# A change to a kernel

A Trainium2 kernel in raw Bass. Each change is traced through the code before it is run; then its result is given, and at the end why.

## The inputs

The reference program's inputs, by name, type and shape:

~~~text
x: float32 [128, 64, 384]
adj: float32 [128, 64, 64]
L0_gnn_W_left: float32 [2, 384, 384]
L0_gnn_W_right: float32 [2, 384, 384]
L0_gnn_W_lin: float32 [2, 384, 384]
L0_gnn_b_lin: float32 [2, 384]
L0_gnn_ln_a: float32 [2, 384]
L0_gnn_ln_b: float32 [2, 384]
L1_gnn_Wl: float32 [2, 384, 384]
L1_gnn_bl: float32 [2, 384]
L1_gnn_Ws: float32 [2, 384, 384]
L1_gnn_bs: float32 [2, 384]
L1_gnn_Wr: float32 [2, 384, 384]
L1_gnn_br: float32 [2, 384]
L1_gnn_ln_w: float32 [2, 384]
L1_gnn_ln_b: float32 [2, 384]
~~~

## The kernel

This version passes the check below. Parts that the changes do not touch are left out, as marked.

~~~python
import numpy as np
import concourse.bass as bass
from concourse import mybir
from contextlib import ExitStack
F32 = mybir.dt.float32
F32R = mybir.dt.float32r
ALU = mybir.AluOpType
ACT = mybir.ActivationFunctionType
AX = mybir.AxisListType
GRAPHS, NODES, D = 128, 64, 384
LAYERS = 2
P = 128
KC = D // P
GT = 4
GROUPS = GRAPHS * NODES // (GT * P)
PAIR = 2
STEPS = GROUPS // PAIR
INST = LAYERS * PAIR
# ... lines 19 to 34 left out
        for which, steps in (("body", (body, body)), ("last", (body, last))):
# ... lines 36 to 45 left out
        return self.done(name, step) + CREDIT
    def free(self, name, step):
        which = "last" if isinstance(step, int) and step == STEPS - 1 else "body"
        return (step + 1) * self.jobs + self.need[which, name]
def following(k):
    return divmod((k + 1) % INST, PAIR)
def as_f32(ap):
    return ap.bitcast(F32)
def flat(ap):
    return ap.rearrange("p t i -> p (t i)")
def identity(pool, ident, zeroed, made):
    pool.memset(ident[:, :], 0.0).then_inc(zeroed, 1)
    pool.wait_ge(zeroed, 1)
    pool.affine_select(out=ident[:, :], in_=ident[:, :], compare_op=ALU.not_equal, fill=1.0, base=0,
                       pattern=[[-1, P]], channel_multiplier=1).then_inc(made, 1)
class Core:
    def __init__(self, nc, ctx, next_weights):
        def sb(name, shape, dt=F32):
            return ctx.enter_context(nc.sbuf_tensor("core_" + name, shape, dt))
        def sem(name):
            return ctx.enter_context(nc.semaphore("core_" + name))
        self.ident = sb("ident", [P, P])
        self.W = [[[sb(f"w{l}{m}{s}", [P, KC, D], F32R) for s in range(2)] for m in range(3)] for l in range(LAYERS)]
        self.X = [sb(f"x{g}", [P, GT, D]) for g in range(PAIR)]
        self.O = [sb(f"o{g}", [P, GT, D]) for g in range(PAIR)]
        self.A = [sb(f"a{g}", [P, GT, P]) for g in range(PAIR)]
        self.bank = [ctx.enter_context(nc.psum_tensor(f"core_bank{i}", [P, 512], F32)) for i in range(RING)]
        self.upair = ctx.enter_context(nc.psum_tensor("core_u", [P, PAIR, 512], F32))
        self.ubank = [self.upair[:, i] for i in range(PAIR)]
        self.next_mats = [(next_weights[m][l], l, m) for l in range(LAYERS) for m in range(3)]
        self.next_w_in = [sem(f"next_w_in{m}") for m in range(len(self.next_mats))]
        self.next_w_hi, self.next_w_lo = sem("next_w_hi"), sem("next_w_lo")
        self.next_x_in, self.next_a_in = sem("next_x_in"), sem("next_a_in")
        self.stored = [sem(f"stored{g}") for g in range(PAIR)]
        self.all_stored = (STEPS + 1) * 16
def network0(nc, core, x, x_t, adj, adj_t, w_left, w_right, w_lin_t, b_lin, ln_a, ln_b, mid, out):
    LEAD = 2
    BLOCK = 32
    def plan():
        order = []
        for k in range(INST):
            l, g = divmod(k, PAIR)
            pl, pg = divmod((k - 1) % INST, PAIR)
            order += [("N", l, g, i) for i in range(LEAD)]
            order += [("C", pl, pg, t) for t in range(GT)]
            order += [("N", l, g, i) for i in range(LEAD, 2 * KC)]
            order += [("H", l, g, t) for t in range(GT)]
        return order
    jobs = Plan(plan(), plan(), [], skips=[("N", *divmod(k, PAIR), 0) for k in range(INST)])
    def combined(it, l, g):
        return it + (l * PAIR + g == INST - 1)
    SLOTS = 4
    ctx = ExitStack()
    with ctx:
        def sb(name, shape, dt=F32):
            return ctx.enter_context(nc.sbuf_tensor("n0_" + name, shape, dt))
        def sem(name):
            return ctx.enter_context(nc.semaphore("n0_" + name))
        ident, W, X, O, A, bank, ubank = core.ident, core.W, core.X, core.O, core.A, core.bank, core.ubank
        bias, gain, beta = (sb(n, [P, LAYERS, D]) for n in ("bias", "gain", "beta"))
        AT = [sb(f"at{g}", [P, GT, P]) for g in range(PAIR)]
        F = sb("f", [P, KC, GT * P])
        SM = [sb(f"sm{g}", [P, GT, 2, P]) for g in range(PAIR)]
        HT = [[sb(f"ht{g}{s}", [P, KC, GT * P], F32R) for s in range(2)] for g in range(PAIR)]
        N = [sb(f"n{s}", [P, KC, 2, GT * P], F32R) for s in range(2)]
        HB = sb("hb", [P, SLOTS, D])
        HL = [sb(f"hl{s}", [P, GT, HLW], F32R) for s in range(2)]
        UM = [sb(f"um{k}", [P, 2, 2, P]) for k in range(2)]
        E = sb("e", [P, GT, P])
        PR = [sb(f"p{s}", [P, GT, P], F32R) for s in range(2)]
        half, mhalf = sb("half", [P, GT]), sb("mhalf", [P, GT])
        ST, MV = sb("st", [P, GT, 6]), sb("mv", [P, GT, 2])
        WS, SD, FC = sb("ws", [P, GT]), sb("sd", [P, GT]), sb("fc", [P, GT])
        ST2, MV2, VE = sb("st2", [P, GT, 6]), sb("mv2", [P, GT, 2]), sb("ve", [P, GT])
        RS, NB = ([sb(f"{n}{g}", [P, GT]) for g in range(PAIR)] for n in ("rs", "nb"))
        scratch, scratch2 = sb("scratch", [P, 8]), sb("scratch2", [P, 4, GT])
# ... lines 122 to 128 stand in the diff
        x_in, a_in, x_free, a_free = ([sem(f"{n}{g}") for g in range(PAIR)] for n in ("x_in", "a_in", "x_free", "a_free"))
        xt_in, xt_lo = [sem(f"xt_in{c}") for c in range(KC)], sem("xt_lo")
        stored = core.stored
        ht_hi, n_hi = sem("ht_hi"), sem("n_hi")
        y_out, xb_in, xt_made, t_lo = sem("y_out"), sem("xb_in"), sem("xt_made"), sem("t_lo")
        u_full, u_masked, u_added = sem("u_full"), sem("u_masked"), sem("u_added")
        e_done, p_done, p_hi, p_lo = sem("e_done"), sem("p_done"), sem("p_hi"), sem("p_lo")
        hl_hi, hl_lo = sem("hl_hi"), sem("hl_lo")
        var_ready, sd_ready, o_ready, var2_ready, rs_ready, nb_ready, o_out = (
            sem(n) for n in ("var_ready", "sd_ready", "o_ready", "var2_ready", "rs_ready", "nb_ready", "o_out"))
        v_done = sem("v_done")
        w_in = [[sem(f"w_in{m}{k}") for k in range(KC)] for m in range(len(stage))]
        c_in, w_hi, w_lo, zeroed, made = (sem(n) for n in ("c_in", "w_hi", "w_lo", "zeroed", "made"))
        MADE = 6
        xg = x.rearrange("(g t p) d -> g p t d", p=P, t=GT)
        og = out.rearrange("(g t p) d -> g p t d", p=P, t=GT)
        yg = mid.rearrange("(g t p) d -> g p t d", p=P, t=GT)
        ybg = mid.rearrange("(g r i) (c q j) -> g q i c r j", r=GT * P // BLOCK, i=BLOCK, q=P // BLOCK, j=BLOCK)
        ag = adj.rearrange("(g t q) j i -> g q j t i", q=2, t=GT)
        atg = adj_t.rearrange("(g t q) i j -> g q i t j", q=2, t=GT)
        LEFT, RIGHT, LIN = range(3)
# ... lines 150 to 160 stand in the diff
        def _(sp):
            def weight(m, k):
                sp.dma_start(stage[m][:, k], mats[m][0][k * P:(k + 1) * P]).then_inc(w_in[m][k], 16)
            def next_weight(i):
                sp.dma_start(raw[(i + 2) % RAW][:, :, :], core.next_mats[i][0].rearrange("(k p) h -> p k h", p=P)).then_inc(core.next_w_in[i], 16)
            def blocks(dst, src, sem):
                for q in range(2):
                    own = slice(q * NODES, (q + 1) * NODES)
                    sp.dma_start(dst[own, :, own], src[q]).then_inc(sem, 16)
            def load_x_t(step, g, c):
                sp.dma_start(F[:, c], x_t[step * PAIR + g][:, c]).then_inc(xt_in[c], 16)
            def load_x(step, g):
                sp.dma_start(X[g][:, :, :], xg[step * PAIR + g]).then_inc(x_in[g], 16)
            def store(step, g):
                sp.wait_ge(o_out, step * PAIR + g + 1)
                sp.dma_start(og[step * PAIR + g], O[g][:, :, :]).then_inc(stored[g], 16)
            for k in range(KC):
                load_x_t(0, 0, k)
                weight(0, k)
            for m in range(1, HEAD_MATS):
                for k in range(KC):
                    weight(m, k)
            sp.wait_ge(made, MADE)
            blocks(A[0], ag[0], a_in[0])
            blocks(AT[0], atg[0], a_in[0])
            for c in range(KC):
                sp.wait_ge(xt_lo, c + 1)
                load_x_t(0, 1, c)
            for l in range(LAYERS):
                for dst, src in ((bias, b_lin), (gain, ln_a), (beta, ln_b)):
                    sp.dma_start(dst[:, l], src[l].partition_broadcast(P)).then_inc(c_in, 16)
            for m in range(HEAD_MATS, len(mats)):
                for k in range(KC):
                    weight(m, k)
            blocks(A[1], ag[1], a_in[1])
            blocks(AT[1], atg[1], a_in[1])
            for g in range(PAIR):
                load_x(0, g)
            for i in range(2):
                sp.wait_ge(w_lo, (i + 3) * KC)
                next_weight(i)
            def turn(it, g):
# ... lines 203 to 209 stand in the diff
                sp.wait_ge(a_free[1], it + 1)
                blocks(A[1], ag[(it + 1) * PAIR + 1], a_in[1])
                turn(it, 0)
                turn(it, 1)
                sp.wait_ge(p_done, it * (2 * INST) + 2 * INST)
                blocks(AT[0], atg[(it + 1) * PAIR], a_in[0])
                for c in range(KC):
                    sp.wait_ge(t_lo, (it * PAIR + 1) * KC + c + 1)
                    load_x_t(it + 1, 0, c)
                for c in range(KC):
                    sp.wait_ge(xt_lo, (it * PAIR + 2) * KC + c + 1)
                    load_x_t(it + 1, 1, c)
                sp.wait_ge(x_free[0], it + 1)
                load_x(it + 1, 0)
                sp.wait_ge(p_done, it * (2 * INST) + 2 * INST + 2)
                blocks(AT[1], atg[(it + 1) * PAIR + 1], a_in[1])
                store(it, 0)
                sp.wait_ge(x_free[1], it + 1)
                load_x(it + 1, 1)
                store(it, 1)
            with sp.Fori(0, STEPS - 1, 1) as it:
                step(it)
            sp.wait_ge(a_free[0], STEPS)
            blocks(A[0], atg[0], core.next_a_in)
            for g in range(PAIR):
                turn(STEPS - 1, g)
            sp.wait_ge(xt_made, STEPS * PAIR * KC)
            for i in range(2, RAW):
                next_weight(i)
            for i in range(RAW, len(core.next_mats)):
                sp.wait_ge(core.next_w_lo, i - RAW + 1)
                next_weight(i)
            sp.wait_ge(x_free[0], STEPS)
            sp.wait_ge(stored[0], 2 * 16)
            sp.dma_start(X[0][:, :, :], og[0]).then_inc(core.next_x_in, 16)
            store(STEPS - 1, 0)
        @block.tensor
        def _(pe):
            pe.wait_ge(made, 1)
            for _ in range(WARM):
                pe.transpose(ubank[0][:, 0:P], ident[:, :], ident[:, :])
            pe.wait_ge(bank_full, jobs.ahead)
            def start(name, it):
                pe.wait_ge(drained, jobs.free(name, it))
                return bank[jobs.bank_of[name]]
            def weight_ready(l, g, kind, k=KC - 1):
                if g == 0:
                    pe.wait_ge(w_lo, (l * HEAD_MATS + kind) * KC + k + 1)
            def project_scores(it, l, g, i, absent=0):
                side, c = i // KC, i % KC
                ps = start(("N", l, g, i), it)
                for k in range(KC):
                    if i == 0:
                        if l == 0:
                            pe.wait_ge(xt_lo, (it * PAIR + g) * KC + k + 1)
                        else:
                            pe.wait_ge(t_lo, (it * PAIR + g) * KC + k + 1)
                    if c == 0:
                        weight_ready(l, g, side, k)
                    for j, (a, b) in enumerate(TERMS):
                        last = pe.matmul(ps[:, :], lhsT=W[l][side][a][:, k, c * P:(c + 1) * P],
                                         rhs=HT[g][b][:, k, :], start=(k == 0 and j == 0), stop=(k == KC - 1 and j == 2))
                last.then_inc(bank_full, 1 + absent)
            def scores(it, l, g):
                n = it * INST + (l * PAIR + g)
                pe.wait_ge(drained, jobs.drained(("N", l, g, 2 * KC - 1), it))
                for k in range(2):
                    pe.wait_ge(u_masked, n * 2 + (k + 1))
                    for t in range(2):
                        cols = slice((2 * k + t) * P, (2 * k + t + 1) * P)
                        for c in range(KC):
                            for j, (a, b) in enumerate(TERMS):
                                last = pe.matmul(ubank[k][:, t * 2 * P:(t + 1) * 2 * P], lhsT=HT[g][a][:, c, cols],
                                                 rhs=N[b][:, c, :, cols], start=(c == 0 and j == 0), stop=(c == KC - 1 and j == 2))
                    last.then_inc(u_full, 1)
            def project(it, l, g, t, absent=0):
                ps = start(("H", l, g, t), it)
                if t == 0:
                    weight_ready(l, g, LIN)
                for c in range(KC):
                    for j, (a, b) in enumerate(TERMS):
                        last = pe.matmul(ps[:, 0:D], lhsT=HT[g][a][:, c, t * P:(t + 1) * P],
                                         rhs=W[l][2][b][:, c, :], start=(c == 0 and j == 0), stop=(c == KC - 1 and j == 2))
                last.then_inc(bank_full, 1 + absent)
            def combine(it, l, g):
                n = it * INST + (l * PAIR + g)
                for t in range(GT):
                    ps = start(("C", l, g, t), combined(it, l, g))
                    pe.wait_ge(p_lo, n * 2 + (t // 2 + 1 + 2))
                    pe.wait_ge(hl_lo, n * GT + (t + 1 + SLOTS))
                    for j, (a, b) in enumerate(TERMS):
                        last = pe.matmul(ps[:, 0:HLW], lhsT=PR[a][:, t, :], rhs=HL[b][:, t, :], start=(j == 0), stop=(j == 2))
                    last.then_inc(bank_full, 1)
            def body(it, first=False, last=False):
                for k in range(INST):
                    l, g = divmod(k, PAIR)
                    none_before = first and k == 0
                    for i in range(LEAD):
                        project_scores(it, l, g, i, GT if none_before and i == LEAD - 1 else 0)
                    if not none_before:
                        combine(it if k else it - 1, *divmod((k - 1) % INST, PAIR))
                    for i in range(LEAD, 2 * KC):
                        project_scores(it, l, g, i)
                    project(it, l, g, 0)
                    project(it, l, g, 1)
                    scores(it, l, g)
                    project(it, l, g, 2)
                    project(it, l, g, 3, LEAD if last and k == INST - 1 else 0)
            body(0, first=True)
            with pe.Fori(1, STEPS - 1, 1) as it:
                body(it)
            body(STEPS - 1, last=True)
            combine(STEPS - 1, LAYERS - 1, PAIR - 1)
        @block.scalar
        def _(act):
            def split_weight(m, k):
                _, l, kind = mats[m]
                act.wait_ge(w_in[m][k], 16)
                act.activation(W[l][kind][0][:, k, :], stage[m][:, k], ACT.Copy).then_inc(w_hi, 1)
            def next_weight(i):
                _, l, m = core.next_mats[i]
                last_use = ("N", l, 1, (m + 1) * KC - 1) if m < LIN else ("H", l, 1, GT - 1)
                act.wait_ge(bank_full, jobs.done(last_use, STEPS - 1))
                act.wait_ge(core.next_w_in[i], 16)
                act.activation(W[l][m][0][:, :, :], raw[(i + 2) % RAW][:, :, :], ACT.Copy).then_inc(core.next_w_hi, 1)
            def split_x(it, g, c):
                if not (isinstance(it, int) and it == 0):
                    act.wait_ge(bank_full, jobs.done(("H", LAYERS - 1, g, GT - 1), it - 1))
                act.wait_ge(xt_in[c], (it * PAIR + g + 1) * 16)
                act.activation(HT[g][0][:, c, :], F[:, c, :], ACT.Copy).then_inc(ht_hi, 1)
            def split_t(it, l, g):
                act.wait_ge(bank_full, jobs.done(("H", l - 1, g, GT - 1), it))
                for c in range(KC):
                    act.wait_ge(xt_made, (it * PAIR + g) * KC + c + 1)
                    act.activation(HT[g][0][:, c, :], F[:, c, :], ACT.Relu).then_inc(ht_hi, 1)
            def split_n(it, l, g, which):
                for i in which:
# ... lines 347 to 355 stand in the diff
                n = it * INST + (l * PAIR + g)
                for k in range(2):
                    act.wait_ge(p_done, n * 2 + (k + 1 + 2))
                    act.activation(PR[0][:, 2 * k:2 * k + 2, :], E[:, 2 * k:2 * k + 2, :], ACT.Copy).then_inc(p_hi, 1)
            def split_h(it, l, g, t):
                act.wait_ge(drained, jobs.drained(("H", l, g, t), it))
                act.activation(HL[0][:, t, 0:D], HB[:, t % SLOTS, :], ACT.Copy).then_inc(hl_hi, 1)
            def normalise(it, g):
                act.wait_ge(nb_ready, it * PAIR + (g + 1))
                for t in range(GT):
                    ins = act.activation(O[g][:, t, :], O[g][:, t, :], ACT.Identity, bias=NB[g][:, t:t + 1], scale=RS[g][:, t:t + 1])
                ins.then_inc(o_out, 1)
            def body(it, first=False, last=False):
                for k in range(INST):
                    l, g = divmod(k, PAIR)
                    nl, ng = following(k)
                    if k == 0:
                        for c in range(KC):
                            split_x(it, ng, c)
                    split_n(it, l, g, range(0, LEAD))
                    if k == INST - 1 and not last:
                        for c in range(KC):
                            split_x(it + 1, ng, c)
# ... lines 379 to 395 stand in the diff
                    if k == 0 and first:
                        for m in range(HEAD_MATS, len(mats)):
                            for c in range(KC):
                                split_weight(m, c)
                    if last and k >= PAIR:
                        next_weight(4 * (k - PAIR))
                        next_weight(4 * (k - PAIR) + 1)
            for c in range(KC):
                split_x(0, 0, c)
                split_weight(0, c)
            for m in range(1, HEAD_MATS):
                for c in range(KC):
                    split_weight(m, c)
            body(0, first=True)
            with act.Fori(1, STEPS - 1, 1) as it:
                body(it)
            body(STEPS - 1, last=True)
            normalise(STEPS - 1, 0)
        @block.gpsimd
        def _(pool):
            identity(pool, ident, zeroed, made)
            for g in range(PAIR):
                pool.memset(A[g][:, :, :], 0.0).then_inc(made, 1)
                pool.memset(AT[g][:, :, :], 0.0).then_inc(made, 1)
            pool.memset(half[:, :], 0.5).then_inc(p_done, 2)
            pool.memset(scratch2[:, :, :], 0.0).then_inc(u_added, 2)
            pool.memset(mhalf[:, :], -0.5).then_inc(made, 1)
            pool.wait_ge(made, MADE)
            pool.memset(as_f32(HL[1][:, :, D:HLW]), 0.0).then_inc(p_lo, 2)
            pool.memset(as_f32(HL[0][:, :, D:HLW]), 1.0).then_inc(hl_lo, SLOTS)
            def next_weight(i):
                _, l, m = core.next_mats[i]
                pool.wait_ge(core.next_w_hi, i + 1)
                pool.tensor_tensor(W[l][m][1][:, :, :], raw[(i + 2) % RAW][:, :, :],
                                   as_f32(W[l][m][0][:, :, :]), ALU.subtract).then_inc(core.next_w_lo, 1)
            def carry_wait(k):
                pool.tensor_tensor(scratch2[:, k, :], half[:, :], half[:, :], ALU.mult)
            def split_x(it, g, c):
                pool.wait_ge(ht_hi, (it * INST + g) * KC + (c + 1))
                pool.tensor_tensor(HT[g][1][:, c, :], F[:, c, :], as_f32(HT[g][0][:, c, :]), ALU.subtract).then_inc(xt_lo, 1)
            def masks(it, g):
                first = isinstance(it, int) and it == 0 and g == 0
                if not first:
                    pool.wait_ge(u_masked, it * (2 * INST) + (2 * (PAIR + g + 1 - INST) + 2))
                pool.wait_ge(a_in[g], (it + 1) * 64)
                carry_wait(g)
                pool.affine_select(out=SM[g][:, :, 1, :], in_=A[g][:, :, :], compare_op=ALU.is_gt, fill=0.0, base=0,
                                   pattern=[[0, GT], [1, P]], channel_multiplier=-1)
                pool.affine_select(out=SM[g][:, :, 0, :], in_=AT[g][:, :, :], compare_op=ALU.is_ge, fill=0.0, base=0,
                                   pattern=[[0, GT], [-1, P]], channel_multiplier=1).then_inc(a_free[g], 1)
            def add_scores(it, l, g):
                n = it * INST + (l * PAIR + g)
                pool.wait_ge(p_lo, n * 2 + 2)
                for k in range(2):
                    pool.wait_ge(u_masked, n * 2 + (k + 1 + 2))
                    pool.tensor_tensor(E[:, 2 * k:2 * k + 2, :], UM[k][:, :, 0, :], UM[k][:, :, 1, :], ALU.add).then_inc(u_added, 1)
            def mask_exp(it, l, g):
                n = it * INST + (l * PAIR + g)
                for k in range(2):
                    pool.wait_ge(e_done, n * 2 + (k + 1))
                    pool.tensor_tensor(E[:, 2 * k:2 * k + 2, :], E[:, 2 * k:2 * k + 2, :], AT[g][:, 2 * k:2 * k + 2, :],
                                       ALU.mult).then_inc(p_done, 1)
            def split_p(it, l, g):
                n = it * INST + (l * PAIR + g)
                for k in range(2):
                    pool.wait_ge(p_hi, n * 2 + (k + 1))
                    pool.tensor_tensor(PR[1][:, 2 * k:2 * k + 2, :], E[:, 2 * k:2 * k + 2, :],
                                       as_f32(PR[0][:, 2 * k:2 * k + 2, :]), ALU.subtract).then_inc(p_lo, 1)
            def split_h(it, l, g, t):
                pool.wait_ge(hl_hi, (it * INST + (l * PAIR + g)) * GT + (t + 1))
                pool.tensor_tensor(HL[1][:, t, 0:D], HB[:, t % SLOTS, :], as_f32(HL[0][:, t, 0:D]), ALU.subtract).then_inc(hl_lo, 1)
            def deviation(it, l, g):
                pool.wait_ge(var_ready, it * INST + (l * PAIR + g + 1))
                pool.tensor_tensor(SD[:, :], MV[:, :, 1], half[:, :], ALU.pow).then_inc(sd_ready, 1)
            def final_deviation(it, g):
                pool.wait_ge(var2_ready, it * PAIR + (g + 1))
                pool.tensor_tensor(RS[g][:, :], VE[:, :], mhalf[:, :], ALU.pow).then_inc(rs_ready, 1)
            def body(it, first=False, last=False):
                for k in range(INST):
                    l, g = divmod(k, PAIR)
                    nl, ng = following(k)
                    if not nl and not (k and last):
                        for c in range(KC):
                            split_x(it + (k == INST - 1), ng, c)
                    if k or not first:
                        deviation(it if k else it - 1, *divmod((k - 1) % INST, PAIR))
                    split_h(it, l, g, 0)
                    split_h(it, l, g, 1)
                    add_scores(it, l, g)
                    mask_exp(it, l, g)
                    split_p(it, l, g)
                    split_h(it, l, g, 2)
                    split_h(it, l, g, 3)
                    if k == 0 and not first:
                        final_deviation(it - 1, 1)
                    if k == 0:
                        masks(it, 1)
                    if k == INST - 1:
                        final_deviation(it, 0)
                        if not last:
                            masks(it + 1, 0)
                    if last and k >= PAIR:
                        next_weight(4 * (k - PAIR))
                        next_weight(4 * (k - PAIR) + 1)
            for c in range(KC):
                split_x(0, 0, c)
            masks(0, 0)
            body(0, first=True)
            with pool.Fori(1, STEPS - 1, 1) as it:
                body(it)
            body(STEPS - 1, last=True)
            deviation(STEPS - 1, LAYERS - 1, PAIR - 1)
        V_STATISTICS, V_FINISH, V_RESIDUAL = 3 * GT - 1, 2, 4 * GT - 1
        V_STEPS = INST * (V_STATISTICS + V_FINISH) + PAIR * V_RESIDUAL
        @block.vector
        def _(dve):
            def split_weight(m, k):
                _, l, kind = mats[m]
                dve.wait_ge(w_hi, m * KC + k + 1)
                dve.tensor_tensor(W[l][kind][1][:, k, :], stage[m][:, k], as_f32(W[l][kind][0][:, k, :]), ALU.subtract).then_inc(w_lo, 1)
            def next_weight(i):
                _, l, m = core.next_mats[i]
                dve.wait_ge(core.next_w_hi, i + 1)
                dve.tensor_tensor(W[l][m][1][:, :, :], raw[(i + 2) % RAW][:, :, :],
                                  as_f32(W[l][m][0][:, :, :]), ALU.subtract)
            dve.memset(scratch[:, 0:1], 0.0).then_inc(drained, CREDIT + jobs.ahead)
            dve.memset(scratch[:, 1:2], 0.0).then_inc(u_masked, 2)
            for g in range(PAIR):
                dve.memset(scratch[:, 2 + g:3 + g], 0.0).then_inc(stored[g], 16)
            dve.memset(scratch[:, 4:5], 0.0).then_inc(v_done, V_STATISTICS + V_FINISH + V_RESIDUAL)
            dve.memset(scratch[:, 5:6], 0.0).then_inc(bank_full, jobs.ahead)
            count = [0]
            def step(ins):
                count[0] += 1
                ins.then_inc(v_done, 1)
                return count[0]
            def own(it, k):
                dve.wait_ge(v_done, it * V_STEPS + k)
            def full(name, it):
# ... lines 535 to 547 stand in the diff
                    hi, lo = as_f32(HT[g][0][:, c, :]), HT[g][1][:, c, :]
                    dve.scalar_tensor_tensor(lo, F[:, c, :], 0.0, hi, ALU.max, ALU.subtract).then_inc(t_lo, 1)
            def split_n(it, l, g, i, absent=0):
                ps = full(("N", l, g, i), it)
                dve.wait_ge(n_hi, (it * INST + (l * PAIR + g)) * (2 * KC) + (i + 1))
                dve.tensor_tensor(N[1][:, i % KC, i // KC, :], ps[:, :], as_f32(N[0][:, i % KC, i // KC, :]),
                                  ALU.subtract).then_inc(drained, 1 + absent)
            def mask_scores(it, l, g, part):
                n = it * INST + (l * PAIR + g)
                if 0 in part:
                    dve.wait_ge(u_added, n * 2 + 2)
                    if l == 0:
                        dve.wait_ge(a_free[g], it + 1)
                for k in part:
                    dve.wait_ge(u_full, n * 2 + (k + 1))
                    dve.tensor_tensor(UM[k][:, :, :, :].rearrange("p t s i -> p (t s i)"), ubank[k][:, :],
                                      SM[g][:, 2 * k:2 * k + 2, :, :].rearrange("p t s i -> p (t s i)"),
                                      ALU.mult).then_inc(u_masked, 1)
            def add_bias(it, l, g, t, absent=0):
                ps = full(("H", l, g, t), it)
                dve.wait_ge(hl_lo, (it * INST + (l * PAIR + g)) * GT + (t + 1))
                dve.tensor_tensor(HB[:, t % SLOTS, :], ps[:, 0:D], bias[:, l, :], ALU.add).then_inc(drained, 1 + absent)
            def statistics(now, it, l, g):
                if l == 0:
                    dve.wait_ge(stored[g], it * 16 + 16)
                for t0 in range(0, GT, 2):
                    pair = (t0, t0 + 1)
                    ps = {t: bank[jobs.bank_of["C", l, g, t]] for t in pair}
                    a = {}
                    for t in pair:
                        s = step(dve.bn_stats(ST[:, t, :], full(("C", l, g, t), combined(it, l, g))[:, 0:D]))
                    own(now, s)
                    for t in pair:
                        step(dve.tensor_scalar(WS[:, t:t + 1], ps[t][:, D:D + 1], 1e-10, 1e-3, ALU.add, ALU.mult))
                    for t in pair:
                        ins = dve.bn_aggr(MV[:, t, :], ST[:, t, :])
                        if t == GT - 1:
                            ins.then_inc(var_ready, 1)
                        else:
                            a[t] = step(ins)
                    for t in pair:
                        if t == GT - 1:
                            dve.wait_ge(var_ready, it * INST + (l * PAIR + g + 1))
                        else:
                            own(now, a[t])
                        dve.scalar_tensor_tensor(O[g][:, t, :], ps[t][:, 0:D], MV[:, t, 0:1], gain[:, l, :],
                                                 ALU.subtract, ALU.mult).then_inc(drained, 1)
            def factors(now, it, l, g):
                dve.wait_ge(sd_ready, it * INST + (l * PAIR + g + 1))
                own(now, step(dve.scalar_tensor_tensor(FC[:, :], SD[:, :], float(np.sqrt(D / (D - 1.0))), WS[:, :], ALU.mult, ALU.add)))
                own(now, step(dve.reciprocal(FC[:, :], FC[:, :])))
                dve.wait_ge(drained, jobs.drained(("C", l, g, GT - 1), combined(it, l, g)))
            def scale(l, g, tiles):
                s = {}
                for t in tiles:
                    ins = dve.scalar_tensor_tensor(O[g][:, t, :], O[g][:, t, :], FC[:, t:t + 1], beta[:, l, :], ALU.mult, ALU.add)
                    if l == LAYERS - 1:
                        s[t] = step(ins)
                    else:
                        ins.then_inc(o_ready, 1)
                return s
            def residual(now, it, g, s):
                dve.wait_ge(x_in[g], (it + 1) * 16)
                for t in range(GT):
                    own(now, s[t])
                    ins = dve.scalar_tensor_tensor(O[g][:, t, :], O[g][:, t, :], 0.0, X[g][:, t, :], ALU.max, ALU.add)
                    if t == GT - 1:
                        ins.then_inc(x_free[g], 1)
                    else:
                        s[t] = step(ins)
                return s
            def final_statistics(now, it, g, s):
                for t in range(GT):
                    if t == GT - 1:
                        dve.wait_ge(x_free[g], it + 1)
                    else:
                        own(now, s[t])
                    s[t] = step(dve.bn_stats(ST2[:, t, :], O[g][:, t, :]))
# ... lines 626 to 634 left out
            def body(it, first=False, last=False):
                count[0] = V_STATISTICS + V_FINISH + V_RESIDUAL if first else 0
                for k in range(INST):
                    l, g = divmod(k, PAIR)
                    nl, ng = following(k)
# ... lines 640 to 664 left out
                    if nl:
                        turn(it, nl, ng)
                    mask_scores(it, l, g, range(1, 2))
                    if nl:
                        split_t(it, nl, ng)
# ... lines 670 to 691 left out
def network1(nc, core, x, adj_t, b_upper, b_self, b_lower, ln_w, ln_b, out):
    UPPER, LOWER, SELF = range(3)
    def plan():
        order = []
        for k in range(INST):
            l, g = divmod(k, PAIR)
            nl, ng = following(k)
            head = [("T", nl, ng, c) for c in range(KC)]
            rows = [[("R", l, g, (t, m)) for m in (UPPER, LOWER, SELF)] for t in range(GT)]
            order += rows[0] + rows[1] + rows[2] + rows[3][:1]
            order += head if nl else []
            order += rows[3][1:]
# ... lines 704 to 707 left out
    BLOCK = 32
    SLOTS = 4
    ctx = ExitStack()
    with ctx:
        def sb(name, shape, dt=F32):
            return ctx.enter_context(nc.sbuf_tensor("n1_" + name, shape, dt))
        def sem(name):
            return ctx.enter_context(nc.semaphore("n1_" + name))
        ident, W, X, O, A, bank = core.ident, core.W, core.X, core.O, core.A, core.bank
# ... lines 717 to 721 left out
        XB = sb("xb", [P, KC, GT * P])
# ... lines 723 to 739 left out
        bank_full = sem("bank_full")
        drained = sem("drained")
        x_in, a_in = [core.next_x_in, sem("x_in1")], [core.next_a_in, sem("a_in1")]
        xb_in, xt_made, xt_lo = sem("xb_in"), sem("xt_made"), sem("xt_lo")
        x_free, a_free, stored = ([sem(f"{n}{g}") for g in range(PAIR)] for n in ("x_free", "a_free", "stored"))
        ht_hi, u_parts, hlo_done, u_full, z_done, et_full = (
            sem(n) for n in ("ht_hi", "u_parts", "hlo_done", "u_full", "z_done", "et_full"))
        em_done, es_done, dg_done, p_hi, p_lo = (
            sem(n) for n in ("em_done", "es_done", "dg_done", "p_hi", "p_lo"))
        hl_hi, hl_lo = sem("hl_hi"), sem("hl_lo")
        var_ready, sd_ready, o_ready, var2_ready, rs_ready, nb_ready, o_out = (
            sem(n) for n in ("var_ready", "sd_ready", "o_ready", "var2_ready", "rs_ready", "nb_ready", "o_out"))
        nm_ready, dev_done = sem("nm_ready"), sem("dev_done")
        mx_done, bias_ready, den_done = (sem(n) for n in ("mx_done", "bias_ready", "den_done"))
        v_done = sem("v_done")
        c_in, made = sem("c_in"), sem("made")
        identr_made, cross_made = sem("identr_made"), sem("cross_made")
# ... lines 757 to 761 left out
        xbg = x.rearrange("(g r i) (c q j) -> g q i c r j", r=GT * P // BLOCK, i=BLOCK, q=P // BLOCK, j=BLOCK)
        XB_DMAS = P // BLOCK
        block = ctx.enter_context(nc.Block())
        @block.sync
        def _(sp):
# ... lines 767 to 772 left out
            def load_xb(step, g):
                for q in range(XB_DMAS):
                    rows = XB[q * BLOCK:(q + 1) * BLOCK, :, :].rearrange("i c (r j) -> i c r j", j=BLOCK)
                    sp.dma_start(rows, xbg[step * PAIR + g][q]).then_inc(xb_in, 16)
            def store(step, g):
                sp.wait_ge(o_out, step * PAIR + g + 2)
                sp.dma_start(og[step * PAIR + g], O[g][:, :, :]).then_inc(stored[g], 16)
# ... lines 780 to 790 left out
            sp.dma_start(xg[GROUPS - 1], O[1][:, :, :]).then_inc(stored[1], 16)
            with sp.Fori(0, STEPS - 1, 1) as it:
                sp.wait_ge(xt_made, (it * PAIR + 2) * KC)
# ... lines 794 to 797 left out
                sp.wait_ge(xt_made, (it * PAIR + 3) * KC)
# ... lines 799 to 811 left out
        def _(pe):
# ... lines 813 to 816 left out
            def head(it, l, g):
                pe.wait_ge(o_ready, it * PAIR + g + 1)
                for c in range(KC):
                    ps = start(("T", l, g, c), it)
                    for t in range(GT):
                        last = pe.transpose(ps[:, t * P:(t + 1) * P], O[g][:, t, c * P:(c + 1) * P], ident[:, :])
                    last.then_inc(bank_full, 1)
            def score_parts(it, l, g):
                pe.wait_ge(em_done, it * INST + (l * PAIR + g + 1))
                for c in range(KC):
# ... lines 827 to 830 left out
                    for t in range(GT):
                        cols = slice(t * P, (t + 1) * P)
# ... lines 833 to 835 left out
            def scores(it, l, g):
                pe.wait_ge(hlo_done, it * INST + (l * PAIR + g + 1))
                for b in range(GT // BT):
                    tiles = slice(b * BT, (b + 1) * BT)
# ... lines 840 to 897 left out
            for c in range(KC):
                for t in range(GT):
                    last = pe.transpose(bank[c][:, t * P:(t + 1) * P], X[0][:, t, c * P:(c + 1) * P], ident[:, :])
                last.then_inc(xt_made, 1)
# ... lines 902 to 907 left out
        def _(act):
            act.activation(identr[:, :], ident[:, :], ACT.Copy).then_inc(identr_made, 1)
            def split_x(it, g, first=False):
                if not first:
                    act.wait_ge(bank_full, jobs.done(("R", LAYERS - 1, g, (GT - 1, SELF)), it - 1))
                for c in range(KC):
                    act.wait_ge(xt_made, (it * PAIR + g) * KC + c + 1)
# ... lines 915 to 921 left out
            def copy_hlo(it, l, g):
                act.wait_ge(u_parts, it * INST + (l * PAIR + g + 1))
                for q in range(2):
                    own = slice(q * NODES, (q + 1) * NODES)
                    ins = act.activation(HLO[own, :, own], low[own, :, own], ACT.Copy)
                ins.then_inc(hlo_done, 1)
            def exps(it, l, g):
                n = it * INST + (l * PAIR + g)
                act.wait_ge(es_done, n + 1)
                act.wait_ge(bias_ready, n + 1)
                for t in range(GT):
                    ins = act.activation(E[:, t, :], high[:, t], ACT.Exp, scale=TEMPER, bias=NT[:, t:t + 1],
                                         accum_out=Z[g][:, t:t + 1])
                ins.then_inc(z_done, 1)
            def deviations(it, l, g):
                act.wait_ge(nm_ready, it * INST + (l * PAIR + g + 1))
                for t in range(GT):
                    ins = act.activation(HS[:, t, :], O[g][:, t, :], ACT.Square, bias=NM[:, t:t + 1], scale=1.0,
# ... lines 940 to 950 left out
            def normalise(it, g):
                act.wait_ge(nb_ready, it * PAIR + (g + 2))
                for t in range(GT):
                    ins = act.activation(O[g][:, t, :], O[g][:, t, :], ACT.Identity, bias=NB[g][:, t:t + 1], scale=RS[g][:, t:t + 1])
                ins.then_inc(o_out, 1)
            def body(it, first=False, last=False):
                for k in range(INST):
# ... lines 958 to 974 left out
                    if on:
                        exps(*ahead)
# ... lines 977 to 983 left out
            exps(0, 0, 0)
# ... lines 985 to 1067 left out
        def _(dve):
# ... lines 1069 to 1086 left out
            def turn_x(it, g, first=False):
                m = it * PAIR + g
                dve.wait_ge(xb_in, m * (XB_DMAS * 16))
                if not first:
                    dve.wait_ge(xt_lo, (m - 1) * KC)
                for c in range(KC):
                    dve.transpose(XT[g][:, c, :], XB[:, c, :]).then_inc(xt_made, 1)
# ... lines 1094 to 1127 left out
            def sums(it, l, g):
# ... lines 1129 to 1133 left out
                for t in range(GT):
                    ps = full(("C", l, g, t), it)
                    step(dve.tensor_scalar(SS[:, t:t + 1], ps[:, D:D + 1], DG[:, t:t + 1], None, ALU.add))
                    dve.scalar_tensor_tensor(O[g][:, t, :], HS[:, t, :], DG[:, t:t + 1], ps[:, 0:D],
# ... lines 1138 to 1148 left out
            def centre(l, g, tiles):
                for t in tiles:
                    ins = dve.scalar_tensor_tensor(O[g][:, t, :], O[g][:, t, :], NM[:, t:t + 1], gain[:, l, :],
# ... lines 1152 to 1154 left out
            def scale(now, it, l, g, tiles):
# ... lines 1156 to 1159 left out
                for t in tiles:
                    ins = dve.scalar_tensor_tensor(O[g][:, t, :], O[g][:, t, :], FC[:, t:t + 1], beta[:, l, :], ALU.mult, ALU.add)
# ... lines 1162 to 1166 left out
            def residual(now, it, g, tiles, s):
# ... lines 1168 to 1170 left out
                for t in tiles:
                    if not carried:
                        own(now, s[t])
                    ins = dve.scalar_tensor_tensor(O[g][:, t, :], O[g][:, t, :], 0.0, X[g][:, t, :], ALU.max, ALU.add)
# ... lines 1175 to 1178 left out
            def final_statistics(now, it, g, s):
                for t in range(GT):
# ... lines 1181 to 1184 left out
                    s[t] = step(dve.bn_stats(ST2[:, t, :], O[g][:, t, :]))
# ... lines 1186 to 1264 left out
            for t in range(GT):
                ins = dve.tensor_scalar(O[1][:, t, :], O[1][:, t, :], RS[1][:, t:t + 1], NB[1][:, t:t + 1], ALU.mult, ALU.add)
# ... lines 1267 to 1277 left out
def kernel(**inputs):
# ... lines 1279 to 1282 left out
    rows = np.asarray(inputs["x"]).reshape(GROUPS, GT * P, KC, P)
    laid = {"x": np.asarray(inputs["x"]).reshape(GRAPHS * NODES, D),
            "x_t": rows.transpose(0, 3, 2, 1),
# ... lines 1286 to 1294 left out
    mid = nc.dram_tensor("mid", (PAIR * GT * P, D), F32, kind="Internal").ap()
# ... lines 1296 to 1298 left out
~~~

## The check

Each version is built for the chip and then run in the instruction-level simulator with its race detector on. The run must end, and the outputs must be finite and agree with the reference within bounds. A version can fail by a data race, a semaphore race, a deadlock, NaN or inf, wrong values, a read of memory that it has not written, or a refusal by the build. The simulator fills memory that was never written with NaN and refuses most reads of bytes that still belong to an earlier tile. The race detector takes semaphore waits and drains, with what follows from them, as order. Queue order serves between TensorE's matmuls and transposes, except in the row-tile case below; on another engine it does not order a compute instruction's write after an earlier compute instruction's read, whatever the distance. It also counts as data races, when nothing orders them, two engines on one PSUM bank and 32-partition quadrant, reads included; two matmuls from different row tiles of one tiling mode into one bank and quadrant; and two Pool instructions in which different Q7 cores both read or both write the same 16 partitions, the cores being counted from each operand's start partition. A wait on an engine's compute instruction covers its earlier compute instructions. Most reads of SBUF or PSUM bytes last written under another tensor's name are refused, padding included.

## Change 1, to the kernel above

~~~diff
--- before.py
+++ after.py
@@ -122,7 +122,7 @@
         RAW = 4
         staging = sb("staging", [P, RAW * KC * D])
         raw = [staging[:, i * KC * D:(i + 1) * KC * D].rearrange("p (k h) -> p k h", k=KC) for i in range(RAW)]
-        XB = staging[:, 0:KC * GT * P].rearrange("p (c n) -> p c n", c=KC)
+        XB = staging[:, 0:KC * GT * P].rearrange("p (h c n) -> p h c n", h=2, c=KC)
         stage = [r[:, :, :] for r in raw] + [o[:, 0:KC, :] for o in O]
         bank_full = sem("bank_full")
         drained = sem("drained")
@@ -150,11 +150,12 @@
         mats = [(w[l], l, kind) for l in range(LAYERS) for kind, w in ((LEFT, w_left), (RIGHT, w_right), (LIN, w_lin_t))]
         HEAD_MATS = len(mats) // LAYERS
         WARM = 18
-        def load_blocks(engine, it, g, part):
-            engine.wait_ge(y_out, (it * PAIR + g + 1) * (GT * 16))
+        def load_blocks(engine, it, g, pair, part):
+            engine.wait_ge(y_out, (it * PAIR + g) * (GT * 16) + (pair + 1) * 32)
+            r = slice(pair * (2 * P // BLOCK), (pair + 1) * (2 * P // BLOCK))
             for q in part:
-                rows = XB[q * BLOCK:(q + 1) * BLOCK, :, :].rearrange("i c (r j) -> i c r j", j=BLOCK)
-                engine.dma_start(rows, ybg[g][q]).then_inc(xb_in, 16)
+                rows = XB[q * BLOCK:(q + 1) * BLOCK, pair].rearrange("i c (r j) -> i c r j", j=BLOCK)
+                engine.dma_start(rows, ybg[g][q][:, :, r]).then_inc(xb_in, 16)
         QUARTERS = P // BLOCK
         block = ctx.enter_context(nc.Block())
         @block.sync
@@ -203,7 +204,8 @@
                 for t in range(GT):
                     sp.wait_ge(o_ready, (it * PAIR + g) * GT + (t + 1))
                     sp.dma_start(yg[g][:, t], O[g][:, t, :]).then_inc(y_out, 16)
-                load_blocks(sp, it, g, range(0, QUARTERS // 2))
+                load_blocks(sp, it, g, 0, range(QUARTERS))
+                load_blocks(sp, it, g, 1, range(0, QUARTERS // 2))
             def step(it):
                 sp.wait_ge(a_free[0], it + 1)
                 blocks(A[0], ag[(it + 1) * PAIR], a_in[0])
@@ -347,9 +349,9 @@
                     name = ("N", l, g, i)
                     act.wait_ge(bank_full, jobs.done(name, it))
                     act.activation(N[0][:, i % KC, i // KC, :], bank[jobs.bank_of[name]][:, :], ACT.Copy).then_inc(n_hi, 1)
-            def exps(it, l, g):
-                n = it * INST + (l * PAIR + g)
-                for k in range(2):
+            def exps(it, l, g, part):
+                n = it * INST + (l * PAIR + g)
+                for k in part:
                     act.wait_ge(u_added, n * 2 + (k + 1 + 2))
                     act.activation(E[:, 2 * k:2 * k + 2, :], E[:, 2 * k:2 * k + 2, :], ACT.Exp, scale=TEMPER).then_inc(e_done, 1)
             def split_p(it, l, g):
@@ -379,17 +381,18 @@
                     if k < PAIR and not first:
                         normalise(it - 1, k)
                     split_n(it, l, g, range(LEAD, 2 * KC))
+                    if nl:
+                        act.wait_ge(xt_made, (it * PAIR + ng) * KC)
+                        load_blocks(act, it, ng, 1, range(QUARTERS // 2, QUARTERS))
                     split_h(it, l, g, 0)
                     split_h(it, l, g, 1)
-                    if nl:
-                        act.wait_ge(xt_made, (it * PAIR + ng) * KC)
-                        load_blocks(act, it, ng, range(QUARTERS // 2, QUARTERS))
                     if last and k == INST - 1:
                         next_weight(2)
                         next_weight(3)
-                    exps(it, l, g)
+                    exps(it, l, g, range(0, 1))
                     if nl:
                         split_t(it, nl, ng)
+                    exps(it, l, g, range(1, 2))
                     split_p(it, l, g)
                     split_h(it, l, g, 2)
                     split_h(it, l, g, 3)
@@ -535,13 +538,13 @@
                 dve.wait_ge(bank_full, jobs.done(name, it))
                 return bank[jobs.bank_of[name]]
             def turn(it, l, g):
-                dve.wait_ge(xb_in, (it * PAIR + g + 1) * (QUARTERS * 16))
+                dve.wait_ge(xb_in, (it * PAIR + g + 1) * (2 * QUARTERS * 16))
                 if g == 0:
                     dve.wait_ge(xt_lo, (it * PAIR + 2) * KC)
                 else:
                     dve.wait_ge(t_lo, (it * PAIR + g) * KC)
                 for c in range(KC):
-                    dve.transpose(F[:, c, :], XB[:, c, :]).then_inc(xt_made, 1)
+                    dve.transpose(F[:, c, :].rearrange("p (h n) -> p h n", h=2), XB[:, :, c, :]).then_inc(xt_made, 1)
             def split_t(it, l, g):
                 for c in range(KC):
                     dve.wait_ge(ht_hi, (it * INST + (l * PAIR + g)) * KC + (c + 1))
~~~

### Trace

1. Hunks in order.
- XB: the view over `staging[:, 0:1536]` becomes `p h c n` with h=2, c=3, n=256; the bytes stay the same.
- `load_blocks`: gains `pair`, waits on a partial count of `y_out`, and moves 8 of the 16 row blocks per DMA, incrementing `xb_in`.
- SP `turn`: calls it for pair 0 with four quarters and for pair 1 with quarters 0 and 1.
- ACT `exps`: takes `part`.
- ACT body: `load_blocks` for pair 1, quarters 2 and 3, now comes before `split_h` 0 and 1; `split_t` sits between the two exps parts.
- DVE `turn`: waits for 128 per turn instead of 64 and transposes through 3-D patterns into F.

2. Shapes. `XB[q*32:(q+1)*32, pair]` is [32, 3, 256], and the rearrange with j=32 gives [32, 3, 8, 32]. `ybg[g][q]` has dims i, c, r, j with 16 for r. With `r = slice(pair * (2 * P // BLOCK), ...)` pair 0 takes r 0..7 and pair 1 takes r 8..15, so the source is [32, 3, 8, 32] too. Row within the group is r*32+i, so r 0..7 is rows 0..255, exactly tiles t=0,1 of `yg` (row t*128+p). Column j of half h lands at n=(r mod 8)*32+j, and the transpose sends half h, column n to F column h*256+n. That is the old position r*32+j, so the layout agrees. Partitions are taken from dim 0 on the SBUF side.

3. Transpose operands. Output is `F[:, c, :]` as [128, 2, 256], input `XB[:, :, c, :]` as [128, 2, 256] with step 768 between halves. Each run holds eight 32-column blocks, so 32×32 blocks do not straddle a half. The Trainium skill does not say whether this instruction takes two free dims; nothing printed refuses it. This stays a residual doubt.

4. `xb_in` totals. Per turn SP issues 4+2 DMAs and ACT 2, each adding 16: 8*16=128. DVE waits `(it * PAIR + g + 1) * (2 * QUARTERS * 16)`: 128 at it=0,g=0, 256 at it=0,g=1, and the last turn at it=7 (STEPS=8: GROUPS=16, PAIR=2) asks 16*128=2048. Each is the full count of everything issued so far, as the next turn's loads wait for o_ready of the next group, or for `xt_made` on ACT. No partial wait here.

5. `y_out` on SP. The writers are `for t in range(GT)`: `sp.wait_ge(o_ready, (it * PAIR + g) * GT + (t + 1))` then `sp.dma_start(yg[g][:, t], O[g][:, t, :]).then_inc(y_out, 16)`. Only after all four are issued does SP reach `load_blocks(sp, it, g, 0, ...)`, whose wait is `(it * PAIR + g) * (GT * 16) + (pair + 1) * 32`.
- it=0, g=0: stores t=0..3 are all issued, up to 64 in flight; the wait asks 32.
- it=3, g=1: base 7*64=448; the wait asks 480 while four stores can lift it to 512.
- it=7, g=1: base 960; the wait asks 992 out of 1024.
The question is whether 32 above base means stores 0 and 1 have landed.

6. The stores share one semaphore. The Trainium skill's DMA page says that completion is not FIFO per issuing engine, and that with DMAs in flight on one semaphore a count may be filled by a later DMA's early engine completions; only the full total proves anything. Increments of stores 2 and 3 can supply part or all of the 32. Does anything else order stores 0 and 1 before the loads? SP waits for `o_ready` before each store, but that concerns DVE's production of O, not landing in `mid`. Having both on the SP queue is no order either, by the same page. So nothing closes the suspicion: the pair-0 loads read `ybg[g][q][:, :, 0:8]`, rows that stores 0 and 1 may still be writing.

7. The old wait asked `(GT * 16)` above base, the whole count, which was sound. The surrounding code separates pieces it wants individually: `xt_in[c]`, `w_in[m][k]`, `x_in[g]` each own a semaphore, while shared ones such as `a_in[g]` are awaited at 64 for all four DMAs. The pair-1 wait of 64 above base is the complete total and remains sound on both SP and ACT. ACT's earlier position therefore does not add the same fault.

8. XB reuse. SP's pair-0 loads overwrite bytes that DVE's preceding turn read. `o_ready` for the next group is incremented by DVE scale; whether that comes after the transposes depends on DVE's body order, whose lines 640 to 664 are left out. The printed calls put `turn` at k=1 and k=2. The old first loads had the same `o_ready` chain before them, through the four stores, and the new loads come after all four `o_ready` waits as well. ACT still holds `xt_made` at `(it * PAIR + ng) * KC`: 0, then 3, then 6.

9. Deadlock on ACT. At k=1 (following (1,0)) ACT waits for `y_out` before `split_h` 0,1. The stores need DVE's layer-0 group-0 results, from C(0,0), which PE runs early in k=1. DVE add_bias for the current instance waits `hl_lo` at n*4+t+1, and with the 4 preset it refers to the preceding instance's `split_h`, so it does not need the delayed ones. Pool's `deviation` precedes its `split_h`, so `sd_ready` is not behind them either. No cycle shows.

10. The exps split. Part 0 waits `u_added` at n*2+3, which follows mask_scores part 0 alone. Then `split_t` needs `xt_made`, and DVE does `turn` before `mask_scores(..., range(1, 2))`. Part 1 needs that second mask, and DVE reaches it without needing `ht_hi`; DVE `split_t` then waits for `ht_hi`, which ACT has produced. Also `split_t` waits for bank_full of H(l-1, ng, 3), earlier in PE order. `e_done` counts still rise 1 then 2 per instance. This closes.

11. Staging reuse with weights. XB covers 1536 elements, raw[0] and part of raw[1] (1152 each), as before. `next_weight(2..3)` on SP write raw[0], raw[1] only after `xt_made` reaches STEPS*PAIR*KC=48, which follows the last transposes. ACT's first load follows `y_out`, hence SP's earlier `w_lo` waits.

12. Weighing. Layout, totals and deadlock hold. The one solid fault is the wait on `y_out` at 32 above base while four DMAs on that semaphore may be in flight: different increments can meet it, on every turn from it=0, g=0. Its consequence would be an unordered read of `mid`, so a data race is the second description of the same fault; an unlucky schedule would give stale values. The wait itself is met first and does not depend on the schedule, so a semaphore race is the forecast, with the transpose's 3-D operands a lesser doubt.

Verdict before the run: it fails with a semaphore race (chance of passing: 7 in 100).

### Result

The version failed with a semaphore race.

~~~text
SemaphoreRace: SP (I-158) waits for semaphore $128 n0_y_out >= 32, which can be met by SP (I-140) (incremented it to 16), SP (I-144) (incremented it to 32) and also by SP (I-148) (incremented it to 48), SP (I-152) (incremented it to 64): on hardware the wait may pass after either.
~~~

## Trying a fix

Step 6 of the trace found it. SP (I-158) is the first pair-0 wait, at 32: stores 0 and 1 (I-140, I-144) should fill it, but stores 2 and 3 (I-148, I-152) can. Each pair of stores needs a semaphore of its own, awaited at its full count.

~~~diff
--- before.py
+++ after.py
@@ -131,5 +131,5 @@
         stored = core.stored
         ht_hi, n_hi = sem("ht_hi"), sem("n_hi")
-        y_out, xb_in, xt_made, t_lo = sem("y_out"), sem("xb_in"), sem("xt_made"), sem("t_lo")
+        y_out, xb_in, xt_made, t_lo = [sem(f"y_out{h}") for h in range(2)], sem("xb_in"), sem("xt_made"), sem("t_lo")
         u_full, u_masked, u_added = sem("u_full"), sem("u_masked"), sem("u_added")
         e_done, p_done, p_hi, p_lo = sem("e_done"), sem("p_done"), sem("p_hi"), sem("p_lo")
@@ -152,5 +152,5 @@
         WARM = 18
         def load_blocks(engine, it, g, pair, part):
-            engine.wait_ge(y_out, (it * PAIR + g) * (GT * 16) + (pair + 1) * 32)
+            engine.wait_ge(y_out[pair], (it * PAIR + g + 1) * 32)
             r = slice(pair * (2 * P // BLOCK), (pair + 1) * (2 * P // BLOCK))
             for q in part:
@@ -204,5 +204,5 @@
                 for t in range(GT):
                     sp.wait_ge(o_ready, (it * PAIR + g) * GT + (t + 1))
-                    sp.dma_start(yg[g][:, t], O[g][:, t, :]).then_inc(y_out, 16)
+                    sp.dma_start(yg[g][:, t], O[g][:, t, :]).then_inc(y_out[t // 2], 16)
                 load_blocks(sp, it, g, 0, range(QUARTERS))
                 load_blocks(sp, it, g, 1, range(0, QUARTERS // 2))
~~~

Each turn adds exactly 32 to `y_out[0]` and 32 to `y_out[1]`, so a wait at 32 per turn needs both stores of its pair. The next turn's stores follow through `xb_in`, the transposes and `o_ready`. SP and ACT both wait on the second semaphore at its total. One more semaphore is needed, and a left-out line might use `y_out`. The transpose through 3-D patterns is still unproved and is the larger risk. Chance of passing: 80 in 100.

The patched version passed the check.

The run confirms that a count of 32 per pair and turn closes the reported fault, and that nothing else fails this check; the patched version was not run on a chip. The patch cures the fault and keeps the whole change, at the price of one more semaphore. That the next turn's stores follow the transposes through `o_ready` rested partly on left-out DVE lines. No other printed place needs the same repair.

## Why change 1 failed

The deciding rule is that a wait for part of the increments in flight on one semaphore does not tell which DMAs made them. It comes from the Trainium skill's DMA page, on completion order and shared semaphores. Before the change the wait asked `(it * PAIR + g + 1) * (GT * 16)`, every increment issued so far. By the same page a chip could be harmed too, which is not run.

The trace in hindsight. The forecast was right, and steps 5 to 7 decided it; step 7 also clears the pair-1 wait correctly. Step 2 is loose in one place: inside each 32-column block the transpose swaps partition and column, so column n as such does not go to F column h*256+n; its conclusion that the layout agrees stands. The patched version keeps the 3-D transpose, the 128 per turn on `xb_in`, the moved ACT loads and the split `exps`, so the doubt of step 3 is settled and the conclusions of steps 4, 9 and 10 hold for this check, though no chip has run it. Step 8 leaned on left-out DVE lines; the pass settles that for this check as well.

To carry over. When a wait for all DMAs on a shared semaphore is cut to a wait for the first few, check every other DMA that increments the semaphore. Each must be ordered after the wait or after the increments that the wait counts; if one is ordered after neither, the partial count does not show that the awaited ones have landed.
